# A change to a kernel

A Trainium2 kernel in raw Bass. Each change is traced through the code before it is run; then its result is given, and at the end why.

## The inputs

The reference program's inputs, by name, type and shape:

~~~text
x: float32 [1, 512, 512]
ctx_1024: float32 [1, 8192, 512]
itok_BxS_0_4095: int32 [1, 512]
itok_BxS2_1_4095: int32 [1, 8192]
L0_xattn_W_q: float32 [512, 512]
L0_xattn_b_q: float32 [512]
L0_xattn_W_kv: float32 [512, 1024]
L0_xattn_b_kv: float32 [1024]
L0_xattn_W_o: float32 [512, 512]
L0_xattn_b_o: float32 [512]
L0_attn_w_qkv: float32 [512, 1536]
L0_attn_w_o: float32 [512, 512]
L0_attn_log_scale: float32 [16]
L0_ffn_router_w: float32 [32, 512]
L0_ffn_router_bias: float32 [32]
L0_ffn_gate_w: float32 [32, 128, 512]
L0_ffn_up_w: float32 [32, 128, 512]
L0_ffn_down_w: float32 [32, 512, 128]
L0_ffn_sgate_w: float32 [512, 512]
L0_ffn_sup_w: float32 [512, 512]
L0_ffn_sdown_w: float32 [512, 512]
~~~

## The kernel

This version passes the check below. Parts that the changes do not touch are left out, as marked.

~~~python
import math
from contextlib import ExitStack
import concourse.bass as bass
# ... lines 4 to 9 stand in the diff
AX = mybir.AxisListType.X
T = 512
D = 512
NCH = 16
NE = 36
# ... lines 15 to 71 left out
VALUES_END = queue_
def on_pe(kt):
    return kt % 8 == 7
def sums_done(z):
    g, kt = z // 64, z % 64
# ... lines 77 to 88 stand in the diff
    with ExitStack() as top:
        program(nc, A, out, top)
def program(nc, A, out, top):
    def sem(name):
        return top.enter_context(nc.semaphore(name))
# ... lines 94 to 98 left out
    def load(queue, to, of):
        to, of = (a.bitcast(F32) if a.dtype == F32R else a for a in (to, of))
        return queue.dma_start(to, of)
    pe, act, dve, pool, sp = nc.tensor, nc.scalar, nc.vector, nc.gpsimd, nc.sync
    kscr = nc.dram_tensor("kscr", (4, NCH, 2, 128, 512), F32, kind="Internal").ap()
# ... lines 104 to 111 stand in the diff
    cst = sbp("cst", [128, 48])
    ones = sbp("ones", [128, 32])
    X = sbp("X", [128, 4, 512])
    st6 = sbp("st6", [128, 4, 6])
    mv = sbp("mv", [128, 4, 2])
# ... lines 117 to 294 left out
    def first_act():
        for h in range(2):
            load(act, posi[8:9, h * 512:(h + 1) * 512], A["pos_q"]).then_inc(pos_in, 16)
        load(act, posi[0:8, :], A["pos_k"].rearrange("o (b n) -> (o b) n", b=8)).then_inc(pos_in, 16)
        load(act, cosv[0:9, 0:256], A["c_sel"]).then_inc(pos_in, 16)
# ... lines 300 to 302 left out
        act.copy(yh[0][:, :, :], y[:, :, :]).then_inc(yh_done, 1)
        act.wait_ge(wk_in, 16)
        act.copy(Wh[:, :, 0:512], wk[:, :, :]).then_inc(w_high, 1)
        act.wait_ge(wv_in, 16)
        act.copy(Wh[:, :, 512:1024], wv[:, :, :]).then_inc(w_high, 1)
        for n, (c, u) in enumerate(UNITS):
# ... lines 309 to 313 left out
            if n == 8:
                for g in range(4):
                    act.wait_ge(q_proj, g + 1)
                    act.activation(qe[:, g, :], PS[:, (4, 5, 0, 1)[g], :], ACT.Identity,
                                   bias=cst[:, 8 + g:9 + g]).then_inc(q_out_ps, 1)
                    if g == 0:
                        act.activation(sinq, sinv[:, 1024:1536], ACT.Copy, scale=cst[:, 20:21]).then_inc(tables, 1)
# ... lines 321 to 323 left out
            if u < 4:
                if u == 0 and c > 1:
                    act.wait_ge(kl_done, c - 1)
                act.activation(kr[c % 2][:, u, :], PS[:, 6 + n % 2, :], ACT.Identity,
                               bias=cst[:, 12 + u:13 + u]).then_inc(kv_taken, 1)
# ... lines 329 to 338 left out
    def first_act_side(slot):
# ... lines 340 to 349 left out
        if slot == LAYER_NORM:
# ... lines 351 to 353 left out
            act.copy(wqh[:, :, :], wq[:, :, :]).then_inc(w_high, 1)
# ... lines 355 to 366 left out
        if slot in KEY_HIGH:
# ... lines 368 to 375 left out
            act.copy(khd[c % 2][:, g, 0:512], kr[c % 2][:, g, :]).then_inc(kh_done, 1)
        if slot in QUERY_HIGH:
            g = QUERY_HIGH[slot]
            act.wait_ge(q_turned, 4 * g + 4)
            act.copy(qh[:, g, :], qe[:, g, :]).then_inc(qh_done, 1)
        if slot in Y_HIGH:
# ... lines 382 to 386 left out
            act.copy(yh[c % 2][:, k, :], y[:, k, :]).then_inc(yh_done, 1)
        if slot == FIRST_KEYS:
            act.activation(rstd[:, 0:1], epst[:, 0:1], ACT.Exp)
    def act_rows(g):
        act.wait_ge(rows_made, g + 1)
        act.copy(nmT[32 * g:32 * g + 4, :], PS[0:4, 7 if g else 6, :]).then_inc(row_done, 1)
    def first_dve():
# ... lines 394 to 403 left out
        for i in range(3):
            dve.wait_ge(pos_spread, i + 1)
            dve.tensor_scalar(ang[:, i * 512:(i + 1) * 512], PS[:, i, :], cst[:, 0:1], None, ALU.mult).then_inc(angles, 1)
        dve.wait_ge(angles, 3)
        dve.tensor_scalar(nn[:, :], ang[:, :], INV2PI, MAGIC, ALU.mult, ALU.add).then_inc(angles, 1)
# ... lines 409 to 411 left out
        dve.scalar_tensor_tensor(ang[:, :], nn[:, :], -P2A, ang[:, :], ALU.mult, ALU.add).then_inc(angles, 1)
        dve.wait_ge(angles, 6)
        dve.scalar_tensor_tensor(ang[:, :], nn[:, :], -P2B, ang[:, :], ALU.mult, ALU.add).then_inc(angles, 1)
# ... lines 415 to 566 left out
        for j, to in enumerate((Wh, Wl)):
# ... lines 568 to 572 left out
        for row, part in ((0, 0), (32, 0), (64, 1)):
            load(sp, kp[i][row:row + 32, :, :],
                 kscr[g, c, part].rearrange("(h p) n -> p h n", h=4)).then_inc(k_in[i], 16)
    def load_v(n):
        load(sp, vt[n % 3], vscr[n // NCH, n % NCH].rearrange("p (j n) -> p j n", j=4)).then_inc(v_in[n % 3], 16)
    def first_sp():
        load(sp, ident[:, :], A["c_ident"]).then_inc(const_in, 16)
        load(sp, cst[:, :], A["cst"]).then_inc(const_in, 16)
        load_y(0)
        load(sp, wk[:, :, :], wkv_[:, :, 0:512]).then_inc(wk_in, 16)
        load(sp, wv[:, :, :], wkv_[:, :, 512:1024]).then_inc(wv_in, 16)
        load(sp, X[:, :, :], A["x"].rearrange("o (t p) d -> p (o t) d", p=128)).then_inc(x_in, 16)
        load(sp, wq[:, :, :], A["wq"].rearrange("(k p) n -> p k n", p=128)).then_inc(wq_in, 16)
        sp.wait_ge(yl_dve, 1)
        load_y(1)
        for slot in range(SLOTS):
            if slot == COSINES:
                sp.wait_ge(tables, 4)
                for hf in range(2):
                    for s in range(2):
                        for t, src in ((0, cosv), (1, nn if s == 0 else sinv)):
                            load(sp, cscr[:, hf, s, :, t, :], src[:, hf * 512:(hf + 1) * 512]).then_inc(table_out[hf], 16)
                    sp.wait_ge(table_out[hf], 64)
                    load_cs(hf)
            if slot == QUERY_LOW:
                sp.wait_ge(ql_done, 1)
                load(sp, qscr[0], qh[:, :, :]).then_inc(q_out, 16)
                load(sp, qscr[1], ql[:, :, :]).then_inc(q_out, 16)
# ... lines 601 to 612 left out
            if slot in KEY_LOW:
                c = KEY_LOW[slot]
                sp.wait_ge(kh_done, 4 * c + 4)
                load(sp, kscr[:, c, 0].rearrange("g p n -> p g n"), kh[c % 2][:, :, :]).then_inc(kh_out[c % 2], 16)
                sp.wait_ge(kl_done, c + 1)
                load(sp, kscr[:, c, 1].rearrange("g p n -> p g n"), kl[:, :, :]).then_inc(kl_out, 16)
# ... lines 619 to 631 left out
            if slot % 12 == 11 and slot < UNIT_SLOTS and UNITS[slot // 12][1] == 7:
                c = UNITS[slot // 12][0]
                sp.wait_ge(kv_taken, UNIT[c, 7] + 1)
                load(sp, vscr[:, c].rearrange("g p n -> p g n"), vo[:, :, :]).then_inc(v_out, 16)
# ... lines 636 to 653 left out
    O, DEN = PS[:, 6, :], PS[:, 7, :]
# ... lines 655 to 721 left out
    def second_act():
# ... lines 723 to 726 left out
        for p in range(STEPS):
# ... lines 728 to 739 left out
            if p == 17:
                act.wait_ge(rest_in, 48)
                act.copy(R[2][:, :, :], wo_f[:, :, :]).then_inc(wo_high, 1)
# ... lines 743 to 750 left out
    def take_output(g):
# ... lines 752 to 754 left out
        act.copy(on[g % 2][:, :], O).then_inc(o_taken, 1)
    def split_output(g):
        act.wait_ge(o_scaled, 2 * g + 2)
        act.activation(R[0][:, g, :], on[g % 2][:, :], ACT.Identity, bias=cst[:, 16 + g:17 + g]).then_inc(oT_high, 1)
# ... lines 759 to 771 left out
    def add_up(s):
# ... lines 773 to 784 left out
        else:
            dve.wait_ge(summed, 56 * g + nth - 1)
            dve.tensor_tensor(a[:, :, :], a[:, :, :], P[s % 4][:, :, :], ALU.add).then_inc(summed, 1)
    def scale_output(g):
# ... lines 789 to 793 left out
        dve.tensor_tensor(o[:, :], o[:, :], rec[:, :], ALU.mult).then_inc(o_scaled, 1)
    def low_output(g):
        dve.wait_ge(oT_high, g + 1)
        dve.scalar_tensor_tensor(R[1][:, g, :], on[g % 2][:, :], cst[:, 16 + g:17 + g], R[0][:, g, :].bitcast(F32),
                                 ALU.add, ALU.subtract).then_inc(oT_low, 1)
    def second_pool():
# ... lines 800 to 804 left out
        for p in range(STEPS):
# ... lines 806 to 812 left out
            if 128 <= s < 144 and s % 4 == 1:
# ... lines 814 to 816 left out
                pool.tensor_tensor(X[:, t, :], X[:, t, :], bo[:, :], ALU.add).then_inc(x_bias, 1)
# ... lines 818 to 839 left out
    def second_sp():
# ... lines 841 to 845 left out
        load(sp, n2[:, :], A["c_pos"].to_broadcast([128, 512])).then_inc(rest_in, 16)
        load(sp, wo_f[:, :, :], A["wo_x"].rearrange("(k p) n -> p k n", p=128)).then_inc(rest_in, 16)
        load(sp, bo[:, :], A["b_o"].to_broadcast([128, 512])).then_inc(rest_in, 16)
        for p in range(STEPS):
            if p == 2 * 200 + 1:
                sp.wait_ge(den_made, 3)
                for i in range(2):
                    load(sp, W0[i][:, :, :], wqkv[:, :, i * 512:(i + 1) * 512]).then_inc(qw_in, 16)
# ... lines 854 to 864 left out
    wqkv = A["w_qkv"].rearrange("(k p) n -> p k n", p=128)
# ... lines 866 to 872 left out
    last_, sbe = stack()
    first_pair = sbe("first_pair", [128, 3072])
    rounded, sbr = stack()
    ws = [[sbr(f"w{p_}{x_}", [128, 4, 512], F32R) for p_ in "qk"] for x_ in "hl"]
    rounded.close()
    Wp = sbe("Wp", [128, 3, 3072])
    rw = sbe("rw", [128, 4, 32])
    rb = sbe("rb", [128, 32])
# ... lines 881 to 887 stand in the diff
    qk = [sbq(f"qk{i}", [128, 4, 512]) for i in range(2)]
    swp = [sbq(f"swp{i}", [128, 512]) for i in range(2)]
    idr = sbq("idr", [128, 128], F32R)
    mask = sbq("mask", [128, 256])
# ... lines 892 to 894 left out
    recx = sbq("recx", [128, 512])
    rt = [sbq(f"rt{i}", [128, 512]) for i in range(2)]
    P2 = [xT] + [sbq(f"P2{i}", [128, 4, 512]) for i in (1, 2)]
    PT = [sbq(f"PT{j}", [128, 4, 512 - 128 * j]) for j in range(4)]
# ... lines 899 to 905 stand in the diff
    early_high, roots, xT1_high = (sem("early_high"), sem("roots"),
                                                  sem("xT1_high"))
    vw_high, side_act, raised, at_high = sem("vw_high"), sem("side_act"), sem("raised"), sem("at_high")
    wo2_high, xT2_act = sem("wo2_high"), sem("xT2_act")
    o3_done, qw_low, norms, xT1_low, rotated = (sem("o3_done"), sem("qw_low"), sem("norms"), sem("xT1_low"),
# ... lines 911 to 913 left out
    xT2_dve = sem("xT2_dve")
    w_lows = sem("w_lows")
    pair_in = [sem(f"pair_in{i}") for i in range(11)]
    slot_of = [first_pair[:, :], Wp[:, 0, :], Wp[:, 1, :], Wp[:, 2, :],
               cs2[:, :, :, :].rearrange("p a b c -> p (a b c)")[:, 0:3072]]
    def load_pair(n):
        e = 32 + 2 * n if n < 2 else 2 * (n - 2)
        i = SLOT[n]
        load(sp, slot_of[i].rearrange("p (e n) -> p e n", e=2),
             A["w_e"][e:e + 2].rearrange("e p n -> p e n")).then_inc(pair_in[i], 16)
# ... lines 924 to 971 left out
    def turn_input(nth, made, spare):
        for _ in range(18):
            pe.matmul(PS[:, spare, :], R[3][:, 0, 0:128], R[3][:, 0, :], start=True, stop=True)
        for t in range(4):
            pe.wait_ge(norms, 17 * nth + 14 + t)
# ... lines 977 to 1085 left out
    def third_act():
# ... lines 1087 to 1089 left out
        act.activation(cs2[:, 1, :, :], cs2[:, 1, :, :], ACT.Sin, scale=cst[:, 20:21]).then_inc(sincos, 1)
        act.activation(cs2[:, 0, :, :], cs2[:, 0, :, :], ACT.Sin, scale=-1.0, bias=hpi[:, 0:1]).then_inc(sincos, 1)
        act.wait_ge(o3_done, 2)
        act.activation(R[0][:, 3, :], o3[:, :], ACT.Identity, bias=cst[:, 19:20]).then_inc(early_high, 1)
        act.wait_ge(qw_in, 32)
        act.copy(wh[0][:, :, :], W0[0][:, :, :]).then_inc(early_high, 1)
        act.copy(wh[1][:, :, :], W0[1][:, :, :]).then_inc(early_high, 1)
        act.activation(dmy[:, 0:1], epst[:, 0:1], ACT.Sqrt)
        act.wait_ge(norms, 12)
        act.activation(rstd[:, :], mv[:, :, 1], ACT.Sqrt, bias=epst[:, 0:1]).then_inc(roots, 1)
        split_high(xT1_made, xT1_high)
        act.wait_ge(vw_in, 32)
        act.copy(wh[2][:, :, :], at_[:, :, :]).then_inc(vw_high, 1)
        act.copy(idr[:, :], ident[:, :]).then_inc(vw_high, 1)
        act.copy(mkr[:, :], mask[:, 0:128]).then_inc(vw_high, 1)
# ... lines 1105 to 1107 left out
        for u in range(12):
# ... lines 1109 to 1120 left out
            if 2 < u < 7:
# ... lines 1122 to 1124 left out
                act.copy(R[2][:, u - 3, :], W0[0][:, u - 3, :]).then_inc(wo2_high, 1)
# ... lines 1126 to 1129 left out
        act.wait_ge(norms, 17 + 12)
        act.activation(rstd[:, :], mv[:, :, 1], ACT.Sqrt, bias=epst[:, 0:1]).then_inc(roots, 1)
        for t in (0, 2):
            act.wait_ge(xT2_made, t + 1)
            act.copy(xT[:, :, t * 128:(t + 1) * 128],
                     PS[:, 4 + t, :].rearrange("p (c n) -> p c n", c=4)).then_inc(xT2_act, 1)
    def take_projection(part, u):
# ... lines 1137 to 1140 left out
        else:
            act.copy((qk[1] if part == 1 else V2)[:, u, :], PS[:, side_bank(k), :]).then_inc(side_act, 1)
# ... lines 1143 to 1155 left out
    def take_turned(u):
# ... lines 1157 to 1161 left out
        act.copy(turned_to(qt, j), PS[:, side_bank(k), :].rearrange("p (h n) -> p h n", h=4)).then_inc(side_act, 1)
    def take_shares(g):
# ... lines 1164 to 1167 left out
        act.copy(rt[g % 2][:, :], PS[:, side_bank(k), :]).then_inc(side_act, 1)
    def high_attention(g):
        act.wait_ge(at_done, g + 1)
        act.copy(R[0][:, g, :], at_[:, g, :]).then_inc(at_high, 1)
    def norm_input(nth, bank):
        for qt in range(4):
            dve.wait_ge(outs, 4 * nth + qt + 1)
            dve.tensor_tensor(X[:, qt, :], X[:, qt, :], PS[:, bank + qt, :], ALU.add).then_inc(norms, 1)
            dve.wait_ge(norms, 17 * nth + 3 * qt + 1)
            dve.bn_stats(st6[:, qt, :], X[:, qt, :]).then_inc(norms, 1)
            dve.wait_ge(norms, 17 * nth + 3 * qt + 2)
            dve.bn_aggr(mv[:, qt, :], st6[:, qt, :]).then_inc(norms, 1)
        dve.wait_ge(roots, nth + 1)
        dve.reciprocal(rstd[:, :], rstd[:, :]).then_inc(norms, 1)
        dve.wait_ge(norms, 17 * nth + 13)
        for qt in range(4):
            dve.tensor_scalar(xn2[:, qt, :], X[:, qt, :], mv[:, qt, 0:1], rstd[:, qt:qt + 1],
                              ALU.subtract, ALU.mult).then_inc(norms, 1)
# ... lines 1186 to 1191 left out
    def third_dve():
# ... lines 1193 to 1196 left out
        dve.tensor_tensor(o3[:, :], o3[:, :], rec3[:, :], ALU.mult).then_inc(o3_done, 1)
        dve.wait_ge(early_high, 1)
        dve.scalar_tensor_tensor(R[1][:, 3, :], o3[:, :], cst[:, 19:20], R[0][:, 3, :].bitcast(F32),
                                 ALU.add, ALU.subtract).then_inc(o3_done, 1)
# ... lines 1201 to 1225 left out
        for t in (1, 3):
            dve.wait_ge(xT2_made, t + 1)
            dve.tensor_copy(xT[:, :, t * 128:(t + 1) * 128],
                            PS[:, 4 + t, :].rearrange("p (c n) -> p c n", c=4)).then_inc(xT2_dve, 1)
    def rotate(part, g):
# ... lines 1231 to 1239 left out
        dve.tensor_tensor(x, x, cs2[:, 0, g, :], ALU.mult).then_inc(rotated, 1)
        dve.tensor_tensor(z, z, cs2[:, 1, g, :], ALU.mult).then_inc(rotated, 1)
        dve.wait_ge(rotated, n + 3)
        dve.tensor_tensor(x, x, z, ALU.add).then_inc(rotated, 1)
# ... lines 1244 to 1259 left out
    def weighted(g):
# ... lines 1261 to 1266 left out
        dve.tensor_copy(recx[:, :].rearrange("p (h o) -> p h o", o=32),
                        den[:, c].rearrange("p (h o) -> p h o", o=1).to_broadcast([128, 16, 32])).then_inc(shares, 1)
        side_emptied(dve, SIDE["share", g])
        dve.wait_ge(pv2_made, g + 1)
        if g == 0:
            dve.wait_ge(w_lows, 8)
        dve.tensor_tensor(at_[:, g, :], PS[:, 7, :], rt[g % 2][:, :], ALU.mult).then_inc(at_done, 1)
    def low_attention(g):
        dve.wait_ge(at_high, g + 1)
# ... lines 1276 to 1282 stand in the diff
        pool.wait_ge(vw_high, 1)
        for k in range(4):
            pool.tensor_tensor(wl[2][:, k, :], at_[:, k, :], wh[2][:, k, :].bitcast(F32), ALU.subtract).then_inc(w_lows, 1)
        pool.wait_ge(side_made, SIDE["project", 2, 3] + 1)
        for k in range(4):
            pool.wait_ge(wo2_high, k + 1)
            pool.tensor_tensor(R[3][:, k, :], W0[0][:, k, :], R[2][:, k, :].bitcast(F32), ALU.subtract).then_inc(w_lows, 1)
    def third_sp():
        sp.wait_ge(den_made, 4)
        load(sp, at_[:, :, :], wqkv[:, :, 1024:1536]).then_inc(vw_in, 16)
        load(sp, mask[:, :], A["c_mask"]).then_inc(vw_in, 16)
        load(sp, rw[:, :, :], A["router_w"].rearrange("(k p) n -> p k n", p=128)).then_inc(router_in, 16)
        load(sp, rb[:, :], A["router_b"].to_broadcast([128, 32])).then_inc(router_in, 16)
        sp.wait_ge(qw_low, 1)
# ... lines 1297 to 1302 stand in the diff
            load_pair(n)
# ... lines 1304 to 1311 stand in the diff
    third_pool()
    third_sp()
    third.close()
    fourth, sbm = stack()
    lg = sbm("lg", [128, 4, 32])
# ... lines 1317 to 1323 stand in the diff
    over = sbm("over", [128, 4, 32])
    place = sbm("place", [128, 4, 32])
    gap = sbm("gap", [128, 32])
    steps = sbm("steps", [128, 32, 7])
# ... lines 1328 to 1346 stand in the diff
    slot_of += [Wq[:, i, :] for i in range(3)]
    G = plain[:, :].rearrange("p (t j d) -> p t j d", t=4, j=4)
    first_rows, gap_rows, tile_rows, step_rows = rows[:, 0:32], rows[:, 32:64], rows[:, 64:95], rows[:, 95:102]
    def weights(n, b):
        return slot_of[SLOT[n]][:, 1536 * b:1536 * (b + 1)]
    def gate_up(n, b, k):
# ... lines 1353 to 1407 stand in the diff
                                gate_up(n, b, k), start=k == 0, stop=k == 3)
# ... lines 1409 to 1415 stand in the diff
    def pair_down(i):
        n = load_of(i)
        pe.wait_ge(hT_done, i + 1)
        if i > 1:
            pe.wait_ge(o_done, i - 1)
        for b in halves(i):
            ins = pe.matmul(PS[64 * b:64 * b + 64, 2 + i % 2, :], hT[i % 2][:, 64 * b:64 * b + 64],
# ... lines 1423 to 1444 stand in the diff
                turn_tokens(i + 1)
            if i < PAIRS:
                pair_products(i)
            if 0 < i <= PAIRS:
# ... lines 1449 to 1490 stand in the diff
        dve.memset(sel8[:, :, 4:8], 3.0e38).then_inc(choice, 1)
# ... lines 1492 to 1499 stand in the diff
            dve.max(m8[:, t, :], lg[:, t, :]).then_inc(choice, 1)
        dve.wait_ge(choice, 7)
        dve.tensor_copy(sel8[:, :, 0:4], m8[:, :, 0:4]).then_inc(choice, 1)
        dve.wait_ge(choice, 8)
# ... lines 1504 to 1510 stand in the diff
        dve.wait_ge(ranks, 1)
        dve.tensor_tensor(steps[:, :, :], count.rearrange("p (e o) -> p e o", o=1).to_broadcast([128, 32, 7]),
                          step_rows.rearrange("p (o s) -> p o s", o=1).to_broadcast([128, 32, 7]), ALU.is_gt).then_inc(choice, 1)
        dve.scalar_tensor_tensor(place[:, :, :], rank, -1.0, of_tokens(first_rows), ALU.mult, ALU.add).then_inc(choice, 1)
# ... lines 1515 to 1528 stand in the diff
        dve.tensor_tensor(over[:, :, :], over[:, :, :], of_tokens(gap[:, :]), ALU.mult).then_inc(choice, 1)
        dve.wait_ge(choice, 27)
        dve.tensor_tensor(place[:, :, :], place[:, :, :], over[:, :, :], ALU.subtract).then_inc(choice, 1)
        dve.wait_ge(choice, 28)
        for t in range(4):
# ... lines 1534 to 1539 stand in the diff
                          tile_rows.rearrange("p (k o) -> p k o", o=1).to_broadcast([128, 31, 32]), ALU.is_le).then_inc(shares4, 1)
# ... lines 1541 to 1547 stand in the diff
        dve.wait_ge(shares4, 3)
        dve.tensor_tensor(c4, place[:, :, :].rearrange("p t (o e) -> p t o e", o=1).to_broadcast([128, 4, 4, 32]),
                          a8[:, :, 0:4].rearrange("p t (j o) -> p t j o", o=1).to_broadcast([128, 4, 4, 32]),
                          ALU.is_equal).then_inc(shares4, 1)
        dve.reciprocal(total[:, :], total[:, :]).then_inc(shares4, 1)
        dve.wait_ge(shares4, 5)
        dve.tensor_tensor(c4, c4, exps[:, :, :].rearrange("p t (o e) -> p t o e", o=1).to_broadcast([128, 4, 4, 32]),
                          ALU.mult).then_inc(shares4, 1)
        dve.wait_ge(shares4, 6)
        dve.tensor_reduce(wj[:, :, :], c4, AX, ALU.add).then_inc(shares4, 1)
        dve.wait_ge(shares4, 7)
        dve.tensor_tensor(wj[:, :, :], wj[:, :, :], total[:, :].rearrange("p (t o) -> p t o", o=1).to_broadcast([128, 4, 4]),
                          ALU.mult).then_inc(shares4, 1)
        dve.wait_ge(shares4, 8)
        dve.tensor_reduce(wsum[:, :], wj[:, :, :], AX, ALU.add).then_inc(shares4, 1)
        dve.wait_ge(shares4, 9)
        dve.tensor_scalar(wsum[:, :], wsum[:, :], 1e-12, None, ALU.max).then_inc(shares4, 1)
        dve.wait_ge(shares4, 10)
        dve.reciprocal(wsum[:, :], wsum[:, :]).then_inc(shares4, 1)
        dve.wait_ge(shares4, 11)
# ... lines 1568 to 1587 stand in the diff
        shared_hidden(0)
# ... lines 1589 to 1602 stand in the diff
                                  ALU.mult).then_inc(h_made, 1)
            if i:
                z = i - 1
                r = 64 * len(halves(z))
                dve.wait_ge(h_turned, z + 1)
# ... lines 1608 to 1688 stand in the diff
    fourth_pool()
    fourth_sp()
    fourth.close()
    last_.close()
    cross.close()
    base.close()
def kernel(**inputs):
    import numpy as np
# ... lines 1697 to 1699 left out
    I = {k: np.asarray(v) for k, v in inputs.items()}
    f = np.float32
    ar = {}
    ar["x"] = I["x"]
    ar["y"] = np.ascontiguousarray(I["ctx_1024"][0].reshape(NCH, 512, 4, 128).transpose(0, 3, 2, 1)).reshape(NCH, 128, 2048)
    ar["pos_q"] = I["itok_BxS_0_4095"]
    ar["pos_k"] = I["itok_BxS2_1_4095"]
    ar["wo_x"] = I["L0_xattn_W_o"]
    ar["b_o"] = I["L0_xattn_b_o"].reshape(1, 512)
    perm_x = np.arange(512)
    hd_, hf_, pr_ = np.meshgrid(np.arange(4), np.arange(2), np.arange(16), indexing="ij")
    perm = np.concatenate([((4 * g + hd_) * 32 + 2 * pr_ + hf_).ravel() for g in range(4)])
    ar["wq"] = np.ascontiguousarray(I["L0_xattn_W_q"][:, perm_x])
    ar["wkv"] = np.ascontiguousarray(I["L0_xattn_W_kv"][:, np.concatenate([perm_x, 512 + np.arange(512)])])
    cols = np.concatenate([perm, 512 + perm, 1024 + np.arange(512)])
    ar["w_qkv"] = np.ascontiguousarray(I["L0_attn_w_qkv"][:, cols])
    ar["w_o"] = I["L0_attn_w_o"]
    invf = (f(1.0) / np.power(f(10000.0), np.arange(0, 32, 2, dtype=f) / f(32))).astype(f)
    gam = np.array((14.134725142, 21.022039639, 25.01085758, 30.424876126, 32.935061588, 37.586178159, 40.918719012,
                    43.327073281, 48.005150881, 49.773832478, 52.970321478, 56.446247697, 59.347044003, 60.831778525,
                    65.112544048, 67.079810529), dtype=f)
    inv2 = (f(1.0) / (gam / gam[0])).astype(f)
    p = np.arange(128)
    cst = np.zeros((128, 48), f)
    cst[:, 0] = invf[p % 16]
    cst[:, 2] = inv2[p % 16]
    cst[:, 3] = invf[p % 16]
    cst[:, 20] = np.where(p % 32 < 16, -1.0, 1.0)
    cst[:, 21] = p
    for g in range(4):
        cst[:, 4 + g] = I["L0_attn_log_scale"][4 * g + p // 32]
        cst[:, 8 + g] = I["L0_xattn_b_q"][perm_x[128 * g + p]]
        cst[:, 12 + g] = I["L0_xattn_b_kv"][perm_x[128 * g + p]]
        cst[:, 16 + g] = I["L0_xattn_b_kv"][512 + 128 * g + p]
    ar["cst"] = cst
    ar["c_ident"] = np.eye(128, dtype=f)
    sel = np.zeros((9, 256), f)
    sel[p // 16, p] = 1.0
    sel[8, 128:] = 1.0
# ... lines 1739 to 1744 stand in the diff
    ar["c_mask"] = np.concatenate([below, below.T], axis=1)
    ar["router_w"] = np.ascontiguousarray(I["L0_ffn_router_w"].T)
    ar["router_b"] = I["L0_ffn_router_bias"].reshape(1, 32)
    gate = np.concatenate([I["L0_ffn_gate_w"], I["L0_ffn_sgate_w"].reshape(4, 128, 512)])
    up = np.concatenate([I["L0_ffn_up_w"], I["L0_ffn_sup_w"].reshape(4, 128, 512)])
    down = np.concatenate([I["L0_ffn_down_w"].transpose(0, 2, 1),
                           I["L0_ffn_sdown_w"].reshape(512, 4, 128).transpose(1, 2, 0)])
    w_e = np.empty((NE, 128, 1536), f)
    w_e[:, :, 0:512] = gate.reshape(NE, 128, 4, 128).transpose(0, 3, 2, 1).reshape(NE, 128, 512)
    w_e[:, :, 512:1024] = up.reshape(NE, 128, 4, 128).transpose(0, 3, 2, 1).reshape(NE, 128, 512)
    w_e[:, :, 1024:1536] = down
    ar["w_e"] = w_e
    nc = _bacc.Bacc("TRN2", target_bir_lowering=False, num_devices=1, dynamic_dma_scratch_size=2048)
    feed, A = {}, {}
    for name, a in ar.items():
        a = np.ascontiguousarray(a)
        feed["in_" + name] = a
        A[name] = nc.dram_tensor("in_" + name, a.shape, _mybir.dt.from_np(a.dtype), kind="ExternalInput").ap()
    out = nc.dram_tensor("out_0", (1, 512, 512), _mybir.dt.float32, kind="ExternalOutput").ap()
    build(nc, A, out)
    r = _run(nc, [feed], core_ids=[0])
    return r.results[0]["out_0"]
~~~

## The check

Each version is built for the chip and then run in the instruction-level simulator with its race detector on. The run must end, and the outputs must be finite and agree with the reference within bounds. A version can fail by a data race, a semaphore race, a deadlock, NaN or inf, wrong values, a read of memory that it has not written, or a refusal by the build. The simulator fills memory that was never written with NaN and refuses most reads of bytes that still belong to an earlier tile.

## Change 1, to the kernel above

~~~diff
--- before.py
+++ after.py
@@ -4,6 +4,7 @@
 from concourse import mybir
 F32 = mybir.dt.float32
 F32R = mybir.dt.float32r
+BF16 = mybir.dt.bfloat16
 I32 = mybir.dt.int32
 ALU = mybir.AluOpType
 ACT = mybir.ActivationFunctionType
@@ -77,12 +78,16 @@
     return 56 * g + kt - kt // 8 + (not on_pe(kt))
 SLOTS_1 = 2048
 PAIRS = 32
-SLOT = list(range(11)) + [0, 2, 3, 4, 5, 6, 7] + [8, 9, 10, 0, 2, 3, 4, 7, 8, 9, 10, 0, 2, 3, 4, 7]
+NXS = 6
+NO = 4
+SLOT = list(range(11)) + [0, 1, 2, 3, 4, 5, 6] + [7, 8, 9, 10, 0, 1, 2, 3, 4, 7, 8, 9, 10, 0, 1, 2]
 def slot_use(n):
     before = [k for k in range(n) if SLOT[k] == SLOT[n]]
     return len(before), before[-1] if before else None
 def landed(n):
-    return sum(16 if k < 18 or k == 33 else 32 for k in range(n + 1) if SLOT[k] == SLOT[n] and (k < 18) == (n < 18))
+    return sum(16 if k < 18 or k == 33 else 32 for k in range(n + 1) if SLOT[k] == SLOT[n] )
+def freed_by(n):
+    return slot_use(n)[1]
 def halves(i):
     return range(2 if i < PAIRS - 1 else 1)
 def build(nc, A, out):
@@ -104,8 +109,9 @@
     vscr = nc.dram_tensor("vscr", (4, NCH, 128, 512), F32, kind="Internal").ap()
     cscr = nc.dram_tensor("cscr", (8, 2, 2, 16, 2, 512), F32, kind="Internal").ap()
     qscr = nc.dram_tensor("qscr", (4, 128, 4, 512), F32, kind="Internal").ap()
-    xscr = nc.dram_tensor("xscr", (2 * SLOTS_1, 512), F32, kind="Internal").ap()
-    oscr = nc.dram_tensor("oscr", (2 * SLOTS_1 - 64, 512), F32, kind="Internal").ap()
+    xscr = nc.dram_tensor("xscr", (512, 512), F32, kind="Internal").ap()
+    oscr = nc.dram_tensor("oscr", (2048, 512), F32, kind="Internal").ap()
+    tscr = nc.dram_tensor("tscr", (2 * SLOTS_1, 1), I32, kind="Internal").ap()
     PS = top.enter_context(nc.psum_tensor("PS", [128, 8, 512], F32))
     base, sbp = stack()
     ident = sbp("ident", [128, 128])
@@ -881,7 +887,10 @@
     rows = sbe("rows", [128, 102])
     tri = sbe("tri", [128, 128])
     V2 = sbe("V2", [128, 4, 512])
-    zero = sbe("zero", [128, 512])
+    nobody = sbe("nobody", [128, PAIRS], I32)
+    tri_b = sbe("tri_b", [128, 128], BF16)
+    ones_b = sbe("ones_b", [128, 128], BF16)
+    token = sbe("token", [128, 16], I32)
     xT = sbe("xT", [128, 4, 512])
     third, sbq = stack()
     xn2 = V2
@@ -899,7 +908,7 @@
     at_ = sbq("at", [128, 4, 512])
     wh, wl = ws[0] + [R[2]], ws[1] + [R[3]]
     vw_in, router_in = sem("vw_in"), sem("router_in")
-    blank, xs_out = sem("blank"), sem("xs_out")
+    blank = sem("blank")
     outs, xT1_made, side_made, scored, pv2_made = (sem("outs"), sem("xT1_made"), sem("side_made"), sem("scored"),
                                                    sem("pv2_made"))
     xT2_made = sem("xT2_made")
@@ -1276,7 +1285,10 @@
         dve.tensor_tensor(R[1][:, g, :], at_[:, g, :], R[0][:, g, :].bitcast(F32), ALU.subtract).then_inc(at_low, 1)
     def third_pool():
         pool.wait_ge(den_made, 4)
-        pool.memset(zero[:, :], 0.0).then_inc(blank, 1)
+        pool.memset(nobody[:, :], 1 << 20).then_inc(blank, 1)
+        pool.memset(ones_b[:, :], 1.0).then_inc(blank, 1)
+        pool.wait_ge(router_in, 80)
+        pool.tensor_copy(tri_b[:, :], tri[:, :]).then_inc(blank, 1)
         pool.wait_ge(early_high, 3)
         for k in range(4):
             pool.tensor_tensor(wl[1][:, k, :], W0[1][:, k, :], wh[1][:, k, :].bitcast(F32), ALU.subtract).then_inc(w_lows, 1)
@@ -1297,6 +1309,7 @@
         load(sp, W0[0][:, :, :], A["w_o"].rearrange("(k p) n -> p k n", p=128)).then_inc(qw_in, 16)
         load(sp, rows[:, :], A["c_rows"].to_broadcast([128, 102])).then_inc(router_in, 16)
         load(sp, tri[:, :], A["c_tri"]).then_inc(router_in, 16)
+        load(sp, token[:, :], A["c_token"]).then_inc(router_in, 16)
         load_pair(0)
         sp.wait_ge(side_made, SIDE["project", 1, 3] + 1)
         for n in range(1, 4):
@@ -1304,8 +1317,7 @@
         sp.wait_ge(rotated, 32)
         load_pair(4)
         sp.wait_ge(blank, 1)
-        load(sp, xscr.rearrange("(r p) d -> p r d", p=128),
-             zero[:, :].rearrange("p (o d) -> p o d", o=1).to_broadcast([128, SLOTS_1 // 64, 512])).then_inc(vw_in, 16)
+        load(sp, tscr.rearrange("(p i) o -> p (i o)", i=PAIRS), nobody[:, :]).then_inc(vw_in, 16)
     third_pe()
     third_act()
     third_dve()
@@ -1317,7 +1329,7 @@
     m8 = sbm("m8", [128, 4, 8])
     sel8 = sbm("sel8", [128, 4, 8])
     M = sbm("M", [128, 4, 32])
-    ones_m = sbm("ones_m", [128, 128])
+    Mb = sbm("Mb", [128, 4, 32], BF16)
     shift4 = sbm("shift4", [128, 4])
     exps = sbm("exps", [128, 4, 32])
     total = sbm("total", [128, 4])
@@ -1328,19 +1340,22 @@
     tiles = [sbm(f"tiles{i}", [128, 64]) for i in range(2)]
     a8 = sbm("a8", [128, 4, 8])
     at_slot = sbm("at_slot", [128, 4, 4], I32)
+    row = sbm("row", [128, 4, 4], I32)
+    whose = sbm("whose", [128, PAIRS], I32)
+    whose_x = sbm("whose_x", [128, PAIRS], I32)
     owner = sbm("owner", [128, 31])
-    w_row = sbm("w_row", [128, 31], I32)
+    w_expert = sbm("w_expert", [128, 31], I32)
     cmp_ = sbm("cmp", [128, 992])
     wj = sbm("wj", [128, 4, 4])
     wsum = sbm("wsum", [128, 4])
     hs = [sbm(f"hs{i}", [128, 512]) for i in range(2)]
     sgs = sbm("sgs", [128, 512])
-    xs = [sbm(f"xs{i}", [128, 512]) for i in range(4)]
+    xs = [sbm(f"xs{i}", [128, 512]) for i in range(NXS)]
     xsT = [sbm(f"xsT{i}", [128, 4, 128]) for i in range(2)]
     sg = [sbm(f"sg{i}", [128, 128]) for i in range(2)]
     h = [sbm(f"h{i}", [128, 128]) for i in range(2)]
     hT = [sbm(f"hT{i}", [128, 128]) for i in range(2)]
-    O = [sbm(f"O{i}", [128, 512]) for i in range(3)]
+    O = [sbm(f"O{i}", [128, 512]) for i in range(NO)]
     Wq = sbm("Wq", [128, 3, 3072])
     slot_of += [plain[:, 3072 * i:3072 * (i + 1)] for i in range(2)]
     slot_of += [W0_[:, :, :, :].rearrange("p a b c -> p (a b c)")[:, 0:3072]]
@@ -1353,55 +1368,55 @@
         return weights(n, b)[:, 0:1024].rearrange("p (u k n) -> p u k n", u=2, k=4)[:, :, k, :]
     def load_of(i):
         return 2 + i
-    xs_in = [sem(f"xs_in{i}") for i in range(4)]
-    o_out = [sem(f"o_out{i}") for i in range(3)]
-    more_in = {i: sem(f"more_in{i}") for i in sorted(set(SLOT[18:]))}
+    x_kept, table_made, table_in, x_out = sem("x_kept"), sem("table_made"), sem("table_in"), sem("x_out")
+    xs_in = [sem(f"xs_in{i}") for i in range(NXS)]
+    o_out = [sem(f"o_out{i}") for i in range(NO)]
     g_in = [sem(f"g_in{t}") for t in range(4)]
     routed, ranks, shared_out = sem("routed"), sem("ranks"), sem("shared_out")
     xs_turned, gu_made, h_turned, out_made = sem("xs_turned"), sem("gu_made"), sem("h_turned"), sem("out_made")
     exps_done, silu_done, o_done = sem("exps_done"), sem("silu_done"), sem("o_done")
     choice, shares4 = sem("choice"), sem("shares4")
     xsT_done, h_made, hT_done, x_done = sem("xsT_done"), sem("h_made"), sem("hT_done"), sem("x_done")
-    SHARED = ((4, 5), (2, 3), (4, 5), (6, 7))
+    SHARED = ((4, 5), (2, 3), (4, 5), (4, 5))
     def shared_products(e):
         for i in range(2):
             for k in range(4):
+                if e == 0 and i == 0 and k == 2:
+                    rank_choices()
                 ins = pe.matmul(PS[:, SHARED[e][i], :], weights(e // 2, e % 2)[:, i * 512 + k * 128:i * 512 + (k + 1) * 128],
                                 xT[:, k, :], start=k == 0, stop=k == 3)
             ins.then_inc(gu_made, 1)
-    def hidden(e):
-        return e + 1 if e < 2 else PAIRS + e + 1
     def shared_down(e):
-        pe.wait_ge(h_made, hidden(e))
+        pe.wait_ge(h_made, e + 1)
         for t in range(4):
             if e == 0 and t == 2:
                 pe.wait_ge(h_made, 2)
             ins = pe.matmul(PS[:, t, :], hs[e % 2][:, t * 128:(t + 1) * 128], weights(e // 2, e % 2)[:, 1024:1536],
-                            start=e % 2 == 0, stop=e % 2 == 1)
+                            start=e == 0, stop=e == 3)
         ins.then_inc(shared_out, 1)
     def rank_choices():
         pe.wait_ge(choice, 14)
-        pe.wait_ge(blank, 2)
+        pe.wait_ge(blank, 3)
         for to in range(4):
             for t in range(to + 1):
-                pe.matmul(PS[:, 6, 32 * to:32 * to + 32], (tri if t == to else ones_m)[:, :], M[:, t, :],
+                pe.matmul(PS[:, 6, 32 * to:32 * to + 32], (tri_b if t == to else ones_b)[:, :], Mb[:, t, :],
                           start=t == 0, stop=t == to)
         for t in range(4):
-            ins = pe.matmul(PS[:, 7, 128:160], ones_m[:, :], M[:, t, :], start=t == 0, stop=t == 3)
+            ins = pe.matmul(PS[:, 7, 128:160], ones_b[:, :], Mb[:, t, :], start=t == 0, stop=t == 3)
         ins.then_inc(ranks, 1)
     def turn_tokens(i):
-        pe.wait_ge(xs_in[i % 4], 16 * (i // 4 + 1))
+        pe.wait_ge(xs_in[i % NXS], 16 * (i // NXS + 1))
         if i > 1:
             pe.wait_ge(xsT_done, i - 1)
         for k in range(4):
-            ins = pe.transpose(PS[:, 6 + i % 2, k * 128:(k + 1) * 128], xs[i % 4][:, k * 128:(k + 1) * 128], ident[:, :])
+            ins = pe.transpose(PS[:, 6 + i % 2, k * 128:(k + 1) * 128], xs[i % NXS][:, k * 128:(k + 1) * 128], ident[:, :])
         ins.then_inc(xs_turned, 1)
     def pair_products(i):
         n = load_of(i)
         pe.wait_ge(xsT_done, i + 1)
-        pe.wait_ge((pair_in if n < 18 else more_in)[SLOT[n]], landed(n))
+        pe.wait_ge(pair_in[SLOT[n]], landed(n))
         if i > 1:
-            pe.wait_ge(h_made, 2 + i - 1)
+            pe.wait_ge(h_made, 4 + i - 1)
         for k in range(4):
             for b in halves(i):
                 ins = pe.matmul(PS[64 * b:64 * b + 64, 4 + i % 2, 0:256], xsT[i % 2][:, k, 64 * b:64 * b + 64],
@@ -1409,7 +1424,7 @@
         ins.then_inc(gu_made, 1)
     def turn_hidden(i):
         r = 64 * len(halves(i))
-        pe.wait_ge(h_made, 2 + i + 1)
+        pe.wait_ge(h_made, 4 + i + 1)
         if i > 1:
             pe.wait_ge(hT_done, i - 1)
         pe.transpose(PS[:, i % 2, 0:r], h[i % 2][0:r, :], ident[0:r, 0:r]).then_inc(h_turned, 1)
@@ -1423,22 +1438,24 @@
                             weights(n, b)[:, 1024:1536], start=True, stop=True)
         ins.then_inc(out_made, 1)
     def fourth_pe():
-        pe.wait_ge(xT2_act, 2)
-        pe.wait_ge(xT2_dve, 2)
-        pe.wait_ge(router_in, 64)
+        pe.wait_ge(router_in, 80)
         for t in range(4):
+            pe.wait_ge((xT2_act, xT2_dve)[t % 2], t // 2 + 1)
             for k in range(4):
-                ins = pe.matmul(PS[:, 7, 32 * t:32 * t + 32], xT[:, k, t * 128:(t + 1) * 128], rw[:, k, :],
+                ins = pe.matmul(PS[:, 1, 32 * t:32 * t + 32], xT[:, k, t * 128:(t + 1) * 128], rw[:, k, :],
                                 start=k == 0, stop=k == 3)
         ins.then_inc(routed, 1)
         pe.wait_ge(pair_in[SLOT[0]], landed(0))
         shared_products(0)
-        rank_choices()
         pe.wait_ge(pair_in[SLOT[1]], landed(1))
         shared_products(1)
         shared_down(0)
-        shared_down(1)
+        for e in (2, 3):
+            pe.wait_ge(h_made, e)
+            shared_products(e)
+            shared_down(e - 1)
         turn_tokens(0)
+        shared_down(3)
         pe.wait_ge(x_done, 4)
         for i in range(PAIRS + 2):
             if i + 1 < PAIRS:
@@ -1449,42 +1466,32 @@
                 turn_hidden(i - 1)
             if i > 1:
                 pair_down(i - 2)
-            if i >= PAIRS:
-                pe.wait_ge(h_made, 2 + PAIRS)
-                shared_products(2 + i - PAIRS)
-        pe.wait_ge(o_done, PAIRS)
-        shared_down(2)
-        shared_down(3)
     def fourth_act():
+        act.wait_ge(norms, 34)
+        load(act, xscr.rearrange("(t p) d -> p t d", p=128), xn2[:, :, :]).then_inc(x_kept, 16)
         act.wait_ge(choice, 15)
         for t in range(4):
             act.activation(exps[:, t, :], lg[:, t, :], ACT.Exp, bias=shift4[:, t:t + 1],
                            accum_out=total[:, t:t + 1]).then_inc(exps_done, 1)
-        shared_silu(0)
-        shared_silu(1)
+        for e in range(4):
+            act.wait_ge(gu_made, 2 * e + 1)
+            if e:
+                act.wait_ge(h_made, e)
+            act.activation(sgs[:, :], PS[:, SHARED[e][0], :], ACT.Silu).then_inc(silu_done, 1)
         for i in range(PAIRS + 2):
             if i < PAIRS:
                 r = 64 * len(halves(i))
-                act.wait_ge(gu_made, 4 + i + 1)
+                act.wait_ge(gu_made, 8 + i + 1)
                 if i > 1:
-                    act.wait_ge(h_made, 2 + i - 1)
+                    act.wait_ge(h_made, 4 + i - 1)
                 act.activation(sg[i % 2][0:r, :], PS[0:r, 4 + i % 2, 0:128], ACT.Silu).then_inc(silu_done, 1)
             if i > 1:
                 z = i - 2
                 r = 64 * len(halves(z))
                 act.wait_ge(out_made, z + 1)
-                if z > 2:
-                    act.wait_ge(o_out[z % 3], 16 * (z // 3))
-                act.copy(O[z % 3][0:r, :], PS[0:r, 2 + z % 2, :]).then_inc(o_done, 1)
-        shared_silu(2)
-        shared_silu(3)
-    def gates(e):
-        return 2 * e + 1 if e < 2 else PAIRS + 2 * e + 1
-    def shared_silu(e):
-        act.wait_ge(gu_made, gates(e))
-        if e:
-            act.wait_ge(h_made, hidden(e - 1) if e != 2 else 2)
-        act.activation(sgs[:, :], PS[:, SHARED[e][0], :], ACT.Silu).then_inc(silu_done, 1)
+                if z >= NO:
+                    act.wait_ge(o_out[z % NO], 16 * (z // NO))
+                act.copy(O[z % NO][0:r, :], PS[0:r, 2 + z % 2, :]).then_inc(o_done, 1)
     def of_tokens(a):
         return a.rearrange("p (o e) -> p o e", o=1).to_broadcast([128, 4, 32])
     def choose():
@@ -1492,8 +1499,8 @@
         dve.memset(tiles[0][:, 0:32], 0.0)
         dve.memset(tiles[1][:, 0:32], 0.0).then_inc(choice, 1)
         dve.wait_ge(routed, 1)
-        dve.wait_ge(router_in, 64)
-        dve.tensor_tensor(lg[:, :, :], PS[:, 7, 0:128].rearrange("p (t e) -> p t e", t=4), of_tokens(rb[:, :]),
+        dve.wait_ge(router_in, 80)
+        dve.tensor_tensor(lg[:, :, :], PS[:, 1, 0:128].rearrange("p (t e) -> p t e", t=4), of_tokens(rb[:, :]),
                           ALU.add).then_inc(choice, 1)
         dve.wait_ge(choice, 3)
         for t in range(4):
@@ -1504,7 +1511,7 @@
         for t in range(4):
             dve.match_replace(M[:, t, :], sel8[:, t, :], lg[:, t, :], -3.0e38).then_inc(choice, 1)
         dve.wait_ge(choice, 12)
-        dve.tensor_scalar(M[:, :, :], M[:, :, :], -3.0e38, None, ALU.is_equal).then_inc(choice, 2)
+        dve.tensor_scalar(Mb[:, :, :], M[:, :, :], -3.0e38, None, ALU.is_equal).then_inc(choice, 2)
         dve.tensor_scalar(shift4[:, :], m8[:, :, 0], -1.0, None, ALU.mult).then_inc(choice, 1)
     def give_slots():
         rank, count = PS[:, 6, 0:128].rearrange("p (t e) -> p t e", t=4), PS[:, 7, 128:160]
@@ -1515,14 +1522,14 @@
         dve.wait_ge(choice, 16)
         dve.tensor_reduce(tiles[0][:, 32:64], steps[:, :, :], AX, ALU.add).then_inc(choice, 1)
         dve.wait_ge(choice, 17)
-        dve.tensor_tensor(place[:, :, :], place[:, :, :], M[:, :, :], ALU.mult).then_inc(choice, 1)
+        dve.tensor_tensor(place[:, :, :], place[:, :, :], Mb[:, :, :], ALU.mult).then_inc(choice, 1)
         for i in range(5):
             s = 1 << i
             dve.wait_ge(choice, (18, 20, 22, 23, 24)[i])
             dve.tensor_tensor(tiles[(i + 1) % 2][:, 32:64], tiles[i % 2][:, 32:64], tiles[i % 2][:, 32 - s:64 - s],
                               ALU.add).then_inc(choice, 1)
             if i == 0:
-                dve.scalar_tensor_tensor(over[:, :, :], rank, 64.0, M[:, :, :], ALU.is_ge, ALU.mult).then_inc(choice, 1)
+                dve.scalar_tensor_tensor(over[:, :, :], rank, 64.0, Mb[:, :, :], ALU.is_ge, ALU.mult).then_inc(choice, 1)
         dve.wait_ge(choice, 25)
         dve.scalar_tensor_tensor(gap[:, :], tiles[1][:, 31:63], 64.0, gap_rows, ALU.mult, ALU.add).then_inc(choice, 1)
         dve.wait_ge(choice, 26)
@@ -1534,6 +1541,11 @@
             dve.max(a8[:, t, :], place[:, t, :]).then_inc(choice, 1)
         dve.wait_ge(choice, 32)
         dve.tensor_scalar(at_slot[:, :, :], a8[:, :, 0:4], -1.0, 8192.0, ALU.mult, ALU.add).then_inc(choice, 1)
+        dve.wait_ge(choice, 33)
+        dve.tensor_scalar(row[:, :, :], at_slot[:, :, :], 127, 5, ALU.bitwise_and, ALU.logical_shift_left).then_inc(choice, 1)
+        dve.tensor_scalar(at_slot[:, :, :], at_slot[:, :, :], 7, None, ALU.logical_shift_right).then_inc(choice, 1)
+        dve.wait_ge(choice, 35)
+        dve.tensor_tensor(row[:, :, :], row[:, :, :], at_slot[:, :, :], ALU.bitwise_or).then_inc(choice, 1)
     def find_owners():
         c3 = cmp_[:, :].rearrange("p (k e) -> p k e", e=32)
         dve.tensor_tensor(c3, tiles[1][:, 32:64].rearrange("p (o e) -> p o e", o=1).to_broadcast([128, 31, 32]),
@@ -1541,7 +1553,7 @@
         dve.wait_ge(shares4, 1)
         dve.tensor_reduce(owner[:, :], c3, AX, ALU.add).then_inc(shares4, 1)
         dve.wait_ge(shares4, 2)
-        dve.tensor_scalar(w_row[:, :], owner[:, :], 128.0, cst[:, 21:22], ALU.mult, ALU.add).then_inc(shares4, 1)
+        dve.tensor_scalar(w_expert[:, :], owner[:, :], 31.0, None, ALU.min).then_inc(shares4, 1)
     def weigh_choices():
         c4 = cmp_[:, 0:512].rearrange("p (t j e) -> p t j e", t=4, j=4)
         dve.wait_ge(exps_done, 4)
@@ -1568,20 +1580,16 @@
         dve.tensor_tensor(wj[:, :, :], wj[:, :, :], wsum[:, :].rearrange("p (t o) -> p t o", o=1).to_broadcast([128, 4, 4]),
                           ALU.mult).then_inc(shares4, 1)
     def shared_hidden(e):
-        dve.wait_ge(silu_done, hidden(e))
-        dve.wait_ge(gu_made, gates(e) + 1)
+        dve.wait_ge(silu_done, e + 1)
+        dve.wait_ge(gu_made, 2 * e + 2)
         if e > 1:
             dve.wait_ge(shared_out, e - 1)
         dve.tensor_tensor(hs[e % 2][:, :], sgs[:, :], PS[:, SHARED[e][1], :], ALU.mult).then_inc(h_made, 1)
     def empty_tokens(i):
         dve.wait_ge(xs_turned, i + 1)
         if i > 1:
-            dve.wait_ge(gu_made, 4 + i - 1)
+            dve.wait_ge(gu_made, 8 + i - 1)
         dve.tensor_copy(xsT[i % 2][:, :, :], PS[:, 6 + i % 2, :].rearrange("p (k n) -> p k n", k=4)).then_inc(xsT_done, 1)
-    def add_shared(parts):
-        dve.wait_ge(shared_out, parts)
-        for t in range(4):
-            dve.tensor_tensor(X[:, t, :], X[:, t, :], PS[:, t, :], ALU.add).then_inc(x_done, 1)
     def fourth_dve():
         choose()
         give_slots()
@@ -1589,14 +1597,20 @@
         find_owners()
         shared_hidden(1)
         weigh_choices()
+        shared_hidden(2)
+        dve.wait_ge(table_in, 16)
+        dve.tensor_scalar(whose_x[:, :], whose[:, :], 2, None, ALU.logical_shift_right).then_inc(shares4, 1)
+        shared_hidden(3)
         empty_tokens(0)
-        add_shared(2)
+        dve.wait_ge(shared_out, 4)
+        for t in range(4):
+            dve.tensor_tensor(X[:, t, :], X[:, t, :], PS[:, t, :], ALU.add).then_inc(x_done, 1)
         for i in range(PAIRS + 1):
             if i + 1 < PAIRS:
                 empty_tokens(i + 1)
             if i < PAIRS:
                 r = 64 * len(halves(i))
-                dve.wait_ge(silu_done, 2 + i + 1)
+                dve.wait_ge(silu_done, 4 + i + 1)
                 if i > 1:
                     dve.wait_ge(h_turned, i - 1)
                 dve.tensor_tensor(h[i % 2][0:r, :], sg[i % 2][0:r, :], PS[0:r, 4 + i % 2, 128:256],
@@ -1608,81 +1622,82 @@
                 if z > 1:
                     dve.wait_ge(out_made, z - 1)
                 dve.tensor_copy(hT[z % 2][:, 0:r], PS[:, z % 2, 0:r]).then_inc(hT_done, 1)
-        shared_hidden(2)
-        shared_hidden(3)
+        dve.wait_ge(shares4, 13)
         dve.wait_ge(x_done, 4)
-        add_shared(4)
-        dve.wait_ge(shares4, 12)
-        dve.wait_ge(x_done, 8)
         for t in range(4):
-            dve.wait_ge(g_in[t], 64)
+            dve.wait_ge(g_in[t], 16)
             for j in range(4):
                 if j:
-                    dve.wait_ge(x_done, 8 + 4 * t + j)
+                    dve.wait_ge(x_done, 4 + 4 * t + j)
                 dve.scalar_tensor_tensor(X[:, t, :], G[:, t, j, :], wj[:, t, j:j + 1], X[:, t, :],
                                          ALU.mult, ALU.add).then_inc(x_done, 1)
+    def fetch_tokens(i):
+        if i >= NXS:
+            pool.wait_ge(xs_turned, i - NXS + 1)
+        pool.indirect_dma_start(xs[i % NXS][:, :], None, xscr, bass.IndirectOffsetOnAxis(ap=whose_x[:, i:i + 1], axis=0),
+                                bounds_check=511, oob_is_err=False).then_inc(xs_in[i % NXS], 16)
+    def store_outputs(i):
+        r = 64 * len(halves(i))
+        pool.wait_ge(o_done, i + 1)
+        pool.indirect_dma_start(oscr, bass.IndirectOffsetOnAxis(ap=whose[0:r, i:i + 1], axis=0), O[i % NO][0:r, :], None,
+                                bounds_check=2047, oob_is_err=False).then_inc(o_out[i % NO], 16)
     def fourth_pool():
+        pool.wait_ge(xT2_act, 2)
         pool.wait_ge(xT2_dve, 2)
-        pool.memset(ones_m[:, :], 1.0).then_inc(blank, 1)
-        pool.wait_ge(choice, 33)
+        for i in range(NXS):
+            ins = pool.memset(xs[i][:, :], 0.0)
+        ins.then_inc(blank, 1)
+        pool.wait_ge(choice, 36)
         pool.wait_ge(vw_in, 48)
         for t in range(4):
             for j in range(4):
-                pool.indirect_dma_start(xscr, bass.IndirectOffsetOnAxis(ap=at_slot[:, t, j:j + 1], axis=0), xn2[:, t, :], None,
-                                        bounds_check=2 * SLOTS_1 - 1, oob_is_err=False).then_inc(xs_out, 16)
-        pool.wait_ge(shares4, 3)
-        for n in range(18, 34):
-            before = slot_use(n)[1]
-            if before < 2:
-                pool.wait_ge(shared_out, 2 * before + 2)
-            else:
-                pool.wait_ge(out_made, before - 1)
-            for b in range(2 if n < 33 else 1):
-                k = 2 * (n - 18) + b
-                pool.indirect_dma_start(weights(n, b), None, A["w_e"].rearrange("e p n -> (e p) n"),
-                                        bass.IndirectOffsetOnAxis(ap=w_row[:, k:k + 1], axis=0),
-                                        bounds_check=32 * 128 - 1, oob_is_err=False).then_inc(more_in[SLOT[n]], 16)
-        for i in range(3):
-            pool.wait_ge(o_out[i], 16 * len(range(i, PAIRS, 3)))
-        pool.wait_ge(out_made, PAIRS)
-        for t in range(4):
-            for j in range(4):
-                pool.indirect_dma_start(G[:, t, j, :], None, oscr,
-                                        bass.IndirectOffsetOnAxis(ap=at_slot[:, t, j:j + 1], axis=0),
-                                        bounds_check=2 * SLOTS_1 - 65, oob_is_err=False).then_inc(g_in[t], 16)
-    def load_tokens(i):
-        load(sp, xs[i % 4][:, :], xscr[128 * i:128 * i + 128, :]).then_inc(xs_in[i % 4], 16)
-    def store_pair(i):
-        r = 64 * len(halves(i))
-        sp.wait_ge(o_done, i + 1)
-        load(sp, oscr[128 * i:128 * i + r, :], O[i % 3][0:r, :]).then_inc(o_out[i % 3], 16)
+                pool.indirect_dma_start(tscr, bass.IndirectOffsetOnAxis(ap=row[:, t, j:j + 1], axis=0),
+                                        token[:, 4 * t + j:4 * t + j + 1], None,
+                                        bounds_check=2 * SLOTS_1 - 1, oob_is_err=False).then_inc(table_made, 16)
+        pool.wait_ge(shares4, 13)
+        pool.wait_ge(x_kept, 16)
+        pool.wait_ge(blank, 4)
+        for i in range(NXS):
+            fetch_tokens(i)
+        for i in range(PAIRS + 2):
+            if i + NXS < PAIRS:
+                fetch_tokens(i + NXS)
+            if i > 1:
+                store_outputs(i - 2)
+    def load_further(n, b):
+        k = 2 * (n - 18) + b
+        e = sp.value_load(w_expert[0:1, k:k + 1], min_val=0, max_val=31)
+        load(sp, weights(n, b), A["w_e"][bass.ds(e, 1)].rearrange("e p n -> (e p) n")).then_inc(pair_in[SLOT[n]], 16)
     def fourth_sp():
         sp.wait_ge(outs, 8)
         sp.wait_ge(at_low, 4)
         sp.wait_ge(w_lows, 12)
-        for n in range(5, 9):
+        for n in range(5, 11):
             load_pair(n)
-        sp.wait_ge(xs_out, 16 * 16)
-        for i in range(4):
-            load_tokens(i)
-        load_pair(9)
-        load_pair(10)
-        sp.wait_ge(shared_out, 2)
-        load_pair(11)
-        for i in range(PAIRS + 2):
-            if i + 4 < PAIRS:
-                sp.wait_ge(xs_turned, i + 1)
-                load_tokens(i + 4)
-            if i > 1:
-                store_pair(i - 2)
-                if i - 2 < 6:
-                    sp.wait_ge(out_made, i - 1)
-                    load_pair(12 + i - 2)
+        sp.wait_ge(table_made, 256)
+        load(sp, whose[:, :], tscr.rearrange("(p i) o -> p (i o)", i=PAIRS)).then_inc(table_in, 16)
+        sp.wait_ge(shares4, 3)
+        for n in range(11, 34):
+            before = freed_by(n)
+            if before < 2:
+                sp.wait_ge(shared_out, 2 * before + 2)
+            else:
+                sp.wait_ge(out_made, before - 1)
+            if n < 18:
+                load_pair(n)
+            else:
+                for b in halves(n - 2):
+                    load_further(n, b)
+        for i in range(NO):
+            sp.wait_ge(o_out[i], 16 * len(range(i, PAIRS, NO)))
+        sp.wait_ge(out_made, PAIRS)
         for t in range(4):
-            sp.wait_ge(x_done, 8 + 4 * t + 4)
-            load(sp, out[0, t * 128:(t + 1) * 128, :], X[:, t, :]).then_inc(o_out[t % 3], 16)
-        for i in range(3):
-            sp.wait_ge(o_out[i], 16 * (len(range(i, PAIRS, 3)) + len(range(i, 4, 3))))
+            load(sp, G[:, t, :, :].rearrange("p j d -> p (j d)"),
+                 oscr.rearrange("(t p j) d -> t p (j d)", p=128, j=4)[t]).then_inc(g_in[t], 16)
+        for t in range(4):
+            sp.wait_ge(x_done, 4 + 4 * t + 4)
+            load(sp, out[0, t * 128:(t + 1) * 128, :], X[:, t, :]).then_inc(x_out, 16)
+        sp.wait_ge(x_out, 64)
     fourth_pe()
     fourth_act()
     fourth_dve()
@@ -1739,6 +1754,7 @@
     ar["c_sel"] = sel
     e = np.arange(32, dtype=f)
     ar["c_rows"] = np.concatenate([8192 - 64 * e, SLOTS_1 - 64 - 64 * e, e[0:31], 64 * e[1:8]]).reshape(1, 102).astype(f)
+    ar["c_token"] = (4 * (p[:, None] + 128 * (np.arange(16)[None, :] // 4)) + np.arange(16)[None, :] % 4).astype(np.int32)
     ar["c_tri"] = (p[:, None] < p[None, :]).astype(f)
     ar["c_pos"] = np.arange(512, dtype=f).reshape(1, 512)
     below = np.where(p[None, :] <= p[:, None], 0.0, NEG).astype(f)
~~~

### Trace

1. Hunks in order.
   - BF16 is added; NXS=6, NO=4, a new SLOT list, `landed` without its split at 18, and `freed_by`.
   - DRAM: xscr shrinks to 512 rows, oscr to 2048, and tscr is new (4096 int32).
   - Late base: `zero` goes; nobody, tri_b, ones_b and token arrive.
   - third_pool makes nobody, ones_b and tri_b (blank 1..3). third_sp loads token (router_in 80) and fills tscr (vw_in 48).
   - Fourth buffers: Mb, row, whose, whose_x, w_expert, 6 xs, 4 O.
   - PE: routing in bank 1, `rank_choices` inside `shared_products(0)`, all four shared parts up front, counts based on 4 and 8.
   - ACT stores xscr. DVE computes `row` and `whose_x`.
   - Pool does the table scatter, token gathers and output scatters. SP streams all weights, those of n=18 to 33 with `value_load`, then loads G.

2. SLOT by hand: n=11..17 use 0..6, n=18..21 use 7..10, n=22..26 use 0..4, n=27..30 use 7..10, n=31..33 use 0,1,2. Does each reload wait for the old reader? n=11 has before=0 and waits shared_out 2; n=12 waits shared_out 4; n=13 has before=2 and waits out_made 1, and pair 0 reads n=2. n=22 waits out_made 10 (pair 9, n=11). n=33 has before=24 and waits out_made 23 (pair 22). All are right.

3. `landed`: n=18 gives 16+32=48, and n=33 gives 16+16+32+16=80 on slot 2 (n=2, 13, 24, 33). Could a later load fill an earlier wait? The next load of a slot is issued only after the output of its previous user, so each wait equals everything issued so far. No partial count can meet it.

4. Index arithmetic. Slot s is row s%128 of pair s//128. `row` = (s&127)<<5 | s>>7, which matches `tscr.rearrange("(p i) o -> p (i o)", i=PAIRS)`. The token value is 4*(p+128t)+j, so oscr row 4*token+j matches the G view `(t p j) d`, and `>> 2` gives the xscr row under `(t p) d`. The filler 1<<20 is over 2047, and shifted it is 262144, over 511, so both are skipped. Valid scatter indices are unique, as the Trainium skill's DMA page requires.

5. Choice counts: is_equal gives 14, shift4 15, the four last maxima 32, at_slot 33, row 34, shifted at_slot 35, OR 36. Pool waits 36. The shift overwrites at_slot right after `row` reads it, with no wait between. Is that a race? It is a write after an earlier read on one engine; the skill calls VectorE's queue strict FIFO, and its warning concerns a read after a write. Likely not here: the later instruction itself reads the same elements that it overwrites in place, and at_slot's own input was waited for at 33. Integer bit operations on int32 are exact in raw-bit mode.

6. Mb: bf16 holds 0 and 1 exactly, tri_b and ones_b likewise, and products accumulate in fp32 PSUM. tri_b is copied after router_in 80. The five loads rw, rb, rows, tri and token make 80. Can Pool's earlier wait block SP? SP waits qw_low before rows. The qw_low producer is left out; the printed Pool lines increment only blank and w_lows, so no cycle shows.

7. PSUM. Routing t=0 writes bank 1 after xT2_act 1; that transpose followed norms 31, past the X additions at norms 17+1..17+12. The t waits are act 1, dve 1, act 2, dve 2, each covering its xT slice. Banks 4 and 5 follow all four.
   - lg reads bank 1 before h_made 1, and `shared_down(0)` waits that.
   - Ranks go to banks 6 and 7 while bank 4's group is open; `first_mm` clears only its own bank.
   - Banks 2 and 3 (e=1) are freed by h_made 2 at t==2. Banks 4 and 5 (e=2) wait h_made 2, e=3 waits h_made 3.
   - Banks 0..3 accumulate over e=0..3, start only at e=0, and no other matmul touches them meanwhile.
   - `turn_tokens(0)` overwrites bank 6 after xs_in, which descends from choice 36, past the last rank read at `over`.

8. Cycle test around the table. DVE does hidden(2), then waits table_in. That needs SP's table_made 256, which needs Pool's choice 36 and vw_in 48; DVE passed 36 in `give_slots`. PE reaches products(3) on h_made 3, then blocks in `turn_tokens(0)` on xs_in[0], needing shares4 13. DVE then needs shared_out 2 for hidden(3), incremented by `shared_down(1)` earlier on PE. After `empty_tokens(0)`, `shared_down(3)` has h_made 4. ACT's silu 3 waits gu_made 7 and h_made 3. No cycle.

9. shares4: 3 at w_expert, 12 at the last wj, 13 at whose_x. SP waits 3 before `value_load`; k runs to 30 in width 31, `min` 31 bounds the expert. An unused tile reads expert 31 harmlessly, since its rows have no owner.

10. Pair loop. Fetch 6 waits xs_turned 1, fetch 31 waits 26. xs_in for i=31 is slot 1, count 96: i=1,7,13,19,25,31, six gathers. O: z=4 waits o_out[0] 16, z=31 waits o_out[3] 112, seven earlier stores. Pool at i=2 fetches 8 on xs_turned 3, then stores 0 on o_done 1; PE turned 2 at its i=1, using xs[2], already fetched. Progress holds to the end. Pair 31 uses r=64; its upper xs rows are filler but zeroed or older tokens.

11. Unwritten memory. All six xs are memset before blank 4, and Pool waits blank 4 before gathering. One increment on the last memset covers the rest, because each core takes instructions in order and completion needs all cores. xscr is stored after norms 34 (17+17), and Pool waits x_kept 16. tscr is fully filled before the scatter. oscr's 2048 rows are each written once, and SP waits all o_out before G.

12. Reused SBUF. Pool's memset waits xT2_act 2 and xT2_dve 2, which places PE, ACT and DVE past the third phase. Loads 9 and 10 (Wq[1], Wq[2]) now start after outs 8. Do third buffers still live then? The later printed work uses X, xn2=V2, xT, R[3], st6, mv, rstd and epst, none allocated in `third`. Loads 5 to 8 held the same guards.

13. Address shift. The new small late-base tiles total 704 bytes where zero had 2048, so they stay inside a range guarded by den_made 4. xT and the third buffers move down 1344 bytes, and at_ and mask are loaded on den_made 4. What lies there from the second phase is left out. The fourth set grows 6208 bytes, net 4864; the total cannot be formed.

14. End: x_done 4 after the shared additions, then 4+4t+j; SP waits 4+4t+4 and finally x_out 64. g_in takes one load each, 16. G overwrites plain after out_made 32, past n=16 and 17.

15. No printed line yields a fault. The riskiest new access is the gather through `whose_x` into xs, closed by `pool.wait_ge(shares4, 13)` with x_kept 16 and blank 4. What remains is space, the address shift and builder acceptance of the register-addressed load. The forecast is that it passes.

Verdict before the run: it passes the check (chance of passing: 77 in 100).

### Result

The version passed the check. It also gave the right result on a Trainium2 chip.

## Why change 1 passed

A near version failed with a data race:

~~~text
PsumBankConflict: PSUM bank conflict (core 0): DVE READ(PS) and the earlier PE WRITE(PS) both use PSUM bank 7, partitions 0-31, and nothing orders them: the earlier instruction is PE instruction #6562 and engine DVE is only synchronized with PE instructions through #6559.
Prior Instruction I-15419 :  PE Matmult out=[dt.float32@PS_set+3584:[[4096, 128], [1, 32]]] in=[dt.float32@rw_set+64:[[128, 128], [1, 32]], dt.float32@xT_set+1024:[[2048, 128], [1, 128]]] start_tensor_calc=False stop_tensor_calc=False tile_size=(128, 128) tile_position=(0, 0) 
[cut]
~~~

From that version to this one:

~~~diff
--- before.py
+++ after.py
@@ -1443,5 +1443,5 @@
             pe.wait_ge((xT2_act, xT2_dve)[t % 2], t // 2 + 1)
             for k in range(4):
-                ins = pe.matmul(PS[:, 7, 32 * t:32 * t + 32], xT[:, k, t * 128:(t + 1) * 128], rw[:, k, :],
+                ins = pe.matmul(PS[:, 1, 32 * t:32 * t + 32], xT[:, k, t * 128:(t + 1) * 128], rw[:, k, :],
                                 start=k == 0, stop=k == 3)
         ins.then_inc(routed, 1)
@@ -1501,5 +1501,5 @@
         dve.wait_ge(routed, 1)
         dve.wait_ge(router_in, 80)
-        dve.tensor_tensor(lg[:, :, :], PS[:, 7, 0:128].rearrange("p (t e) -> p t e", t=4), of_tokens(rb[:, :]),
+        dve.tensor_tensor(lg[:, :, :], PS[:, 1, 0:128].rearrange("p (t e) -> p t e", t=4), of_tokens(rb[:, :]),
                           ALU.add).then_inc(choice, 1)
         dve.wait_ge(choice, 3)
~~~

The easiest place to break is the routing block of `fourth_pe`. The change drops the two up-front waits, `pe.wait_ge(xT2_act, 2)` and `pe.wait_ge(xT2_dve, 2)`, for one wait per `t`. The first routing matmuls therefore start on `xT2_act` 1 while later copies out of `PS[:, 4 + t, :]` are still due; for t=3 that is bank 7, read by DVE.

The near version wrote the logits to bank 7. Its message names a PE write at `PS_set+3584`, which is 7 × 512, with `rw_set+64` and `xT_set+1024`: t=0, k=2. The DVE read's own line is cut, but it fits only the t=3 `tensor_copy`: the logits read waits for `routed` 1, which follows every routing matmul. Before the change the same bank was safe because both full waits stood ahead of the loop.

This version writes `PS[:, 1, 32 * t:32 * t + 32]`, a bank outside 4 to 7. Earlier DVE reads of X sums are behind norms 31 (17 + 14), and `shared_down(0)` rewrites bank 1 only after h_made 1, which DVE raises after reading the logits.

The deciding rule is the PSUM page's: two engines must not touch one bank and quadrant at once. The message applies it. This version also ran right on the chip; no chip run of the near version is shown.

The trace in hindsight. The forecast was right. Step 7 decided it: it ordered bank 1 by norms 31 and h_made 1, and had banks 4 and 5 follow all four per-`t` waits. It did not spell out that bank 7 would collide with the pending t=3 copy. Recounts hold: landed 48 and 80, choice 36, shares4 13, xs_in 96, o_out 112, and 6208 − 1344 = 4864 bytes. Steps 6 and 13 rested on left-out lines (the qw_low producer, the second-phase layout and the space total), and step 15 left the register-addressed load to the builder. The pass settles, for this build, the space, the address shift and acceptance of that load.

To carry over. When one wait for all PSUM evacuations is split into a wait per tile, check that the early matmuls' output bank is not one that another engine has yet to read, even where the operands themselves are ready.
